# A change to a kernel

A Trainium2 kernel in raw Bass. Each change is traced through the code before it is run; then its result is given, and at the end why.

## The kernel

This version passes the check below. Parts that the changes do not touch are left out, as marked.

~~~python
from contextlib import ExitStack
import concourse.bass as bass
from concourse import mybir
F32 = mybir.dt.float32
F16 = mybir.dt.float16
I32 = mybir.dt.int32
U32 = mybir.dt.uint32
ACT = mybir.ActivationFunctionType
ALU = mybir.AluOpType
AX = mybir.AxisListType.X
P = 128
D = 256
C = D // P
HEADS, HD = 16, 16
MAGIC = 1.5 * 2.0 ** 23
# ... lines 16 to 22 left out
        self.sem, self.start = sem, start
def gated_flamingo(nc, a, out):
    T = a["x"].shape[0]
    NT = T // P
# ... lines 27 to 32 left out
    EG = 2 * EI
# ... lines 34 to 39 left out
    E = (a["gu0"].shape[0], a["gu1"].shape[0])
    TOPK = (2, 4)
    NG = tuple(((T * TOPK[l] + E[l] * (P - 1)) // P + 1) // 2 for l in range(2))
    NS = tuple(2 * n for n in NG)
# ... lines 44 to 46 left out
    ys = [nc.dram_tensor(f"slot_table_{l}", [NS[l] * P, D], F32, kind="Internal").ap() for l in range(2)]
    with ExitStack() as ctx:
        def sb(name, shape, dt=F32):
            return ctx.enter_context(nc.sbuf_tensor("sb_" + name, shape, dt))
        def sem(name):
            return ctx.enter_context(nc.semaphore(name))
        PS = ctx.enter_context(nc.psum_tensor("PS", [P, 8, 512], F32))
        x_sb = sb("x_sb", [P, NT, D])
        idf = sb("idf", [P, P])
        idh = sb("idh", [P, P], F16)
        ones_h = sb("ones_h", [P, P], F16)
        tri = sb("tri", [P, P], F16)
# ... lines 59 to 61 left out
        io = sb("io", [P, IO], F16)
        rid = sb("rid", [P, NT])
        pio = sb("pio", [P, 1])
        mhalf = sb("mhalf", [P, NT])
        wa0 = sb("wa0", [P, 2, C, 5 * D], F16)
        wqp = sb("wqp", [P, 2, C, 2 * D], F16)
        wkv = sb("wkv", [P, 2, C, 2 * D], F16)
        rw = [sb(f"rw{l}", [P, 2, C, E[l] + 1], F16) for l in range(2)]
        ctxT = sb("ctxT_hl", [P, 2, C, CTX], F16)
        EXP_COLS = 16 * (2 * C * EG + 2 * 2 * D)
        region = sb("region", [P, EXP_COLS], F16)
# ... lines 73 to 78 left out
        sgu = sb("sgu", [P, 2, C, SG], F16)
        sdn = sb("sdn", [P, 2, SFULL + 1, D], F16)
        stg = sb("stg", [P, 4, 2 * EG])
        xnT = sb("xnT", [P, 2, C, T], F16)
# ... lines 83 to 86 left out
        Vi = sb("Vi", [P, KT, D], F16)
        zero = Vi[:, :, :].rearrange("p t d -> p (t d)").bitcast(F32)
        sv = sb("sv", [P, C])
        svw = sb("svw", [P, C])
        brow = sb("brow", [1, 3, 2, D], F16)
# ... lines 92 to 101 left out
        rstd = sb("rstd", [P, NT])
        wk1 = sb("wk1", [P, 4, 512])
        wkh = sb("wkh", [P, 8, 512], F16)
        w0_as_f32 = wa0[:, :, :, :].rearrange("p h c n -> p (h c n)").bitcast(F32)
        xn32 = xnT[:, :, :, :].rearrange("p h c t -> p (h c t)").bitcast(F32)
        low32 = reg32[:, 6144:half // 2].rearrange("p (r n) -> p r n", n=512)
        lg = sb("lg", [P, NT, 17])
        bgh = lg[0:1, :, :].rearrange("p t e -> p (t e)")[:, 0:D].bitcast(F16).rearrange("p (h n) -> p h n", h=2)
        bg = reg32[0:1, 5700:5700 + D]
        ex = sb("ex", [P, NT, 16])
        order = sb("order", [P, 16])
        selm = sb("selm", [P, NT + 1, 16], F16)
        slotv = sb("slotv", [P, NT, 16])
        sm = sb("sm", [P, 16, 16])
        slotk = sb("slotk", [P, 4, NT], F16)
        slotc = sb("slotc", [P, 4, NT], F16)
        slotm = sb("slotm", [P, 4, NT], F16)
        ids = sb("ids", [P, max(NS)], U32)
        place = sb("place", [P, 4, NT], U32)
        idf32 = w0_as_f32[:, 2400:2400 + max(NS)]
# ... lines 122 to 127 stand in the diff
        phase = sem("phase")
        const_ready = sem("const_ready")
        ld_x = sem("ld_x"); ld_ctx = sem("ld_ctx"); ld_w0 = sem("ld_w0"); ld_w1 = sem("ld_w1")
        ld_small = sem("ld_small"); ld_rw = sem("ld_rw")
        hi_done = sem("hi_done"); lo_done = sem("lo_done")
        tg_ready = sem("tg_ready")
        stg_loaded = [sem(f"stg_loaded{i}") for i in range(4)]
        stg_loaded1 = [sem(f"stg_loaded1_{i}") for i in range(4)]
        stg_split = [sem(f"stg_split{i}") for i in range(4)]
# ... lines 137 to 142 stand in the diff
        block = ctx.enter_context(nc.Block())
        def steps(eng, total, unroll, lead, tail, fn):
            rounds = (total - lead - tail) // unroll
            for s in range(lead):
                fn(0, s)
            if rounds > 0:
                with eng.Fori(0, rounds) as i:
                    for s in range(unroll):
                        fn(i * unroll, lead + s)
            for s in range(lead + rounds * unroll, total):
                fn(0, s)
        def at_least(eng, s, base, n):
            if isinstance(base, int) and base + n <= 0:
                return
            assert isinstance(base, int) or n > 0, "a wait on a register's value has to be positive"
            if isinstance(s, Count):
                s, n = s.sem, n + s.start
            if isinstance(base, int):
                if base + n > 0:
                    eng.wait_ge(s, base + n)
            else:
                eng.wait_ge(s, base + n)
# ... lines 165 to 235 left out
        r_rows = both("r_rows", TOPK[0])
        r_list = both("r_list", 1)
        r_numbers = both("r_numbers", 1)
        r_ids = both("r_ids", 1)
        r_place = both("r_place", 1)
        r_tiles = both("r_tiles", 1)
        stored = both("stored", 16 * (NT // 2))
        wstored = both("wstored", 32)
        s_gu = both("s_gu", NSH)
        s_silu = both("s_silu", NSH)
        s_h = both("s_h", NSH)
        s_hh = both("s_hh", NSH)
        s_hl = both("s_hl", NSH)
        s_d = both("s_d", NSH)
        s_accr = both("s_accr", BLK)
        e_xT = both("e_xT", NG[0])
        e_xh = both("e_xh", NG[0])
        e_xl = both("e_xl", NG[0])
        e_gu = both("e_gu", NG[0])
        e_silu = both("e_silu", NG[0])
        e_h = both("e_h", NG[0])
        e_hT = both("e_hT", NG[0])
        e_hh = both("e_hh", NG[0])
        e_hl = both("e_hl", NG[0])
# ... lines 260 to 266 stand in the diff
        c_used = both("c_used", NT)
        xnf_flat = xnf[:, :, :].rearrange("p t d -> p (t d)")
        xg = [xnf_flat[:, 0:2 * XR * PK[l]].rearrange("p (r d) -> p r d", d=PK[l]) for l in range(2)]
        onehot_r = xnf_flat.bitcast(F16).rearrange("p (k r t) -> p k r t", k=4, t=NT)
        onehot_c = [w0_as_f32.bitcast(F16)[:, 0:TOPK[l] * NT * NS[l]].rearrange("p (k j t) -> p k j t", k=TOPK[l], t=NT)
                    for l in range(2)]
        numbers = [w.rearrange("p (r t) -> p r t", t=NT) for w in
# ... lines 274 to 281 stand in the diff
            r = t * P + (P if t >= NT // 2 else 0)
            return ap[r:r + n * P, cols].rearrange("(n p) d -> p n d", p=P)
        LIST_STEP = tuple(2 * k + 4 for k in TOPK)
        FIRST_STEPS = tuple(max(HALF + 2, n + 1) for n in LIST_STEP)
        def route_pe(pe, l):
            n = E[l] + 1
            for j in range(NT // 2 + 1):
                if j < NT // 2:
                    at_least(pe, r_xn[l], 0, j + 1)
                    at_least(pe, r_xd[l], 0, j + 1)
                    at_least(pe, r_xl[l], 0, j - 1)
                    for c in range(C):
                        for i in range(2):
                            last = nc.tensor.transpose(PS[:, j % 2, c * TB + i * P:c * TB + (i + 1) * P],
                                                       xnf[:, 2 * j + i, c * P:(c + 1) * P], idf[:, :])
                    last.then_inc(r_xT[l].sem, 1)
                if j >= 1:
                    at_least(pe, r_xl[l], 0, j)
                    at_least(pe, r_lgc[l], 0, j - 2)
                    for i in range(2):
                        t = 2 * (j - 1) + i
# ... lines 303 to 305 left out
        def counts_pe(pe, l):
            at_least(pe, r_sel[l], 0, 1)
            cnt = PS[:, 6, 0:(NT + 1) * E[l]]
            nc.tensor.matmul(cnt, tri[:, :], selm[:, :, 0:E[l]], start=True, stop=False, skip_group_check=True)
            for t in range(NT):
                last = nc.tensor.matmul(PS[:, 6, (t + 1) * E[l]:(NT + 1) * E[l]], ones_h[:, :],
                                        selm[:, t:t + 1, 0:E[l]].broadcast_to([P, NT - t, E[l]]),
                                        start=False, stop=(t == NT - 1), skip_group_check=True)
            last.then_inc(r_count[l].sem, 1)
        def list_pe(pe, l, k):
            at_least(pe, r_rows[l], 0, k + 1)
            for t in range(NT):
                last = nc.tensor.matmul(PS[:, 7, k * NS[l]:(k + 1) * NS[l]], onehot_r[:, k, :, t], onehot_c[l][:, k, :, t],
                                        start=(k == 0 and t == 0), stop=(t == NT - 1), skip_group_check=True)
            if k == TOPK[l] - 1:
                last.then_inc(r_list[l].sem, 1)
        def tiles_pe(pe, l):
            at_least(pe, r_past[l], 0, 1)
            nc.tensor.matmul(PS[:, 6, 288:288 + NS[l]], tile_e[:, :], idh[:, 0:NS[l]], start=True, stop=True,
                             skip_group_check=True).then_inc(r_texp[l].sem, 1)
# ... lines 326 to 362 left out
        def choose_dve(dve, l, k):
            n, M = E[l], NT * E[l]
            hot = w0_as_f32[:, 0:TOPK[l] * M].rearrange("p (k t e) -> p k t e", k=TOPK[l], e=n)
# ... lines 366 to 369 left out
            nc.vector.tensor_reduce(sm[:, 0, :], src, AX, ALU.max)
# ... lines 371 to 377 left out
            nc.vector.tensor_reduce(sm[:, 8, :], tied, AX, ALU.max)
# ... lines 379 to 382 left out
            if k == TOPK[l] - 1:
                dve.drain()
                nc.vector.tensor_scalar(selm[:, 0:NT, 0:n], left, -1.5e38, None, ALU.is_lt).then_inc(r_sel[l].sem, 1)
        def weights_dve(dve, l):
# ... lines 387 to 390 left out
            if l == 1:
                nc.vector.tensor_reduce(sm[:, 2, :], w, AX, ALU.add)
# ... lines 393 to 396 left out
            if l == 0:
                nc.vector.tensor_reduce(sm[:, 2, :], w, AX, ALU.add)
# ... lines 399 to 406 left out
        def bases_dve(dve, l):
# ... lines 408 to 413 left out
            nc.vector.tensor_scalar(sm[:, 3, 0:n], sm[:, 3, 0:n], MAGIC, -MAGIC, ALU.add, ALU.add)
# ... lines 415 to 417 left out
            nc.vector.tensor_reduce(sm[:, 4, 0:n], pre, AX, ALU.add)
# ... lines 419 to 426 left out
            nc.vector.tensor_reduce(ve[:, 0:1], sm[:, 7, 0:n], AX, ALU.add)
            dve.drain()
            nc.vector.tensor_scalar(tile_e[:, :], ones_h[:, :], ve[:, 0:1], float(n - 1), ALU.mult, ALU.min).then_inc(r_past[l].sem, 1)
        def tiles_dve(dve, l):
            at_least(dve, r_texp[l], 0, 1)
            found = PS[:, 6, 288:288 + NS[l]]
            nc.vector.tensor_copy(texp[:, 0:NS[l]], found[0:1, :]).then_inc(r_tiles[l].sem, 1)
            nc.vector.tensor_copy(texpf[:, 0:NS[l]], found)
        def slots_dve(dve, l):
            n, M, k_ = E[l], NT * E[l], TOPK[l]
# ... lines 437 to 439 left out
            within, tile_, token = slotk[:, 0:k_, :], slotc[:, 0:k_, :], slotm[:, 0:k_, :]
# ... lines 441 to 444 left out
            nc.vector.tensor_reduce(s_, prod, AX, ALU.add)
            dve.drain()
            nc.vector.tensor_copy(place[:, 0:k_, :], s_).then_inc(r_place[l].sem, 1)
            nc.vector.tensor_scalar(c_, s_, 1 / P, 0.5 / P - 0.5, ALU.mult, ALU.add)
            dve.drain()
            nc.vector.tensor_scalar(tile_, c_, MAGIC, -MAGIC, ALU.add, ALU.add)
# ... lines 451 to 455 left out
        def rows_dve(dve, l, k):
            if k == 0:
                at_least(dve, stored[l], 0, 16 * (NT // 2))
                at_least(dve, r_numbers[l], 0, 1)
                dve.drain()
            def of_tokens(w, n):
                return w[:, k:k + 1, :].broadcast_to([P, n, NT])
            nc.vector.tensor_tensor(onehot_c[l][:, k], numbers[l][:, 0:NS[l], :], of_tokens(slotc, NS[l]), ALU.is_equal)
            nc.vector.tensor_tensor(onehot_r[:, k], numbers[l], of_tokens(slotk, P), ALU.is_equal)
            dve.drain()
            nc.vector.tensor_tensor(onehot_c[l][:, k], onehot_c[l][:, k], of_tokens(slotm, NS[l]), ALU.mult)\
                .then_inc(r_rows[l].sem, 1)
        def list_dve(dve, l):
            k_, n = TOPK[l], NS[l]
            found = PS[:, 7, 0:k_ * n].rearrange("p (k j) -> p k j", k=k_)
            at_least(dve, r_list[l], 0, 1)
            nc.vector.tensor_reduce(idf32[:, 0:n], found.rearrange("p k j -> p j k"), AX, ALU.add)
            dve.drain()
            nc.vector.tensor_scalar(idf32[:, 0:n], idf32[:, 0:n], pio[:, 0:1], None, ALU.add)
            dve.drain()
# ... lines 476 to 481 stand in the diff
                choose_dve(dve, l, s)
            elif s == k_:
                weights_dve(dve, l)
            elif s == k_ + 1:
                bases_dve(dve, l)
            elif s == k_ + 2:
                slots_dve(dve, l)
            elif k_ + 3 <= s < 2 * k_ + 3:
                rows_dve(dve, l, s - k_ - 3)
            elif s == LIST_STEP[l] - 1:
                tiles_dve(dve, l)
            elif s == LIST_STEP[l]:
                list_dve(dve, l)
        def route_part_pe(pe, l, s):
            k_ = TOPK[l]
            if s == k_ + 1:
                counts_pe(pe, l)
            elif s == k_ + 3:
                tiles_pe(pe, l)
            elif k_ + 4 <= s < 2 * k_ + 4:
                list_pe(pe, l, s - k_ - 4)
        def table_dma(sp, l):
            for j in range(NT // 2):
                at_least(sp, r_xn[l], 0, j + 1)
                at_least(sp, r_xd[l], 0, j + 1)
                sp.dma_start(token_rows(xw[l], 2 * j, 2, slice(0, D)), xnf[:, 2 * j:2 * j + 2, :]).then_inc(stored[l].sem, 16)
            at_least(sp, r_wd[l], 0, 1)
            for i in range(2):
                t = i * NT // 2
                sp.dma_start(token_rows(xw[l], t, NT // 2, slice(D, PK[l])), ex[:, t:t + NT // 2, 0:E[l]])\
# ... lines 512 to 517 stand in the diff
                sp.dma_start(ys[l][2 * g * P:(2 * g + 2) * P, :].rearrange("(n p) d -> p n d", p=P),
                             yb[g % 2].rearrange("p (n d) -> p n d", n=2)).then_inc(e_st[l][g % 2].sem, 16)
                if l == 0 and g % 3 == 1 and g // 3 < LOOP_ITEMS:
                    load_item(sp, FIRST_ITEMS + 4 + g // 3)
        def out_dma(sp):
            for t in range(NT):
                at_least(sp, c_used[1], 0, t + 1)
                at_least(sp, s_accr[1], 0, t // 4 + 1)
                sp.dma_start(out.rearrange("(t p) d -> t p d", p=P)[t], x_sb[:, t, :]).then_inc(out_done, 16)
        def ffn_pool(pl, l):
            def gather(g):
                at_least(pl, e_h[l], 0, g + 1 - XR)
                for n in range(2):
                    nc.gpsimd.indirect_dma_start(xg[l][:, 2 * (g % XR) + n, :], None, xw[l][:, :],
                                                 bass.IndirectOffsetOnAxis(ap=ids[:, 2 * g + n:2 * g + n + 1], axis=0))\
                        .then_inc(e_ld[l][g % XR].sem, 16)
            if l == 0:
                split_items(pl, 0, FIRST_ITEMS)
            at_least(pl, r_ids[l], 0, 1)
            at_least(pl, stored[l], 0, 16 * (NT // 2))
            at_least(pl, wstored[l], 0, 32)
            pl.wait_ge(zeroed[l], 16)
            for g in range(NG[l]):
                gather(g)
# ... lines 542 to 551 stand in the diff
            for k in range(TOPK[l]):
                nc.gpsimd.indirect_dma_start(yr[l][r][:, k, :], None, ys[l][:, :],
                                             bass.IndirectOffsetOnAxis(ap=place[:, k, t:t + 1], axis=0))\
                    .then_inc(c_ld[l][r].sem, 16)
        def ffn_pe(pe, l):
            def shared_gate_up(s):
                u, k, b = s % 2, s % KSH, s // KSH
                at_least(pe, s_h[l], 0, s - 1)
                for h in range(2 if k < SFULL else 1):
                    last = mm3(PS[:, 2 * u + h, :], lambda i, c: sgu[:, i, c, (2 * k + h) * P:(2 * k + h + 1) * P],
                               lambda j, c: xnT[:, j, c, b * 512:(b + 1) * 512])
                last.then_inc(s_gu[l].sem, 1)
            def shared_down(s):
                k, v = s % KSH, s % HR
                r = P if k < SFULL else SREM
                at_least(pe, s_hl[l], 0, s + 1)
                if k == 0:
                    at_least(pe, s_accr[l], 0, s // KSH)
                for i in range(4):
                    for n, (h, j) in enumerate(HL):
                        last = nc.tensor.matmul(PS[:, 4 + i // 2, i % 2 * D:(i % 2 + 1) * D],
                                                wkh[0:r, HR * h + v, i * P:(i + 1) * P],
                                                sdn[0:r, j, k, :], start=(k == 0 and n == 0 and i % 2 == 0),
                                                stop=(k == KSH - 1 and n == 2), skip_group_check=True)
                last.then_inc(s_d[l].sem, 1)
            at_least(pe, r_lgc[l], 0, NT // 2)
            pe.wait_ge(shared_ready[l], 1)
            for s in range(FIRST_STEPS[l]):
                route_part_pe(pe, l, s)
                if s < HALF:
                    shared_gate_up(s)
                if 2 <= s < HALF + 2:
                    shared_down(s - 2)
            pe.wait_ge(experts_ready[l], 1)
            at_least(pe, r_tiles[l], 0, 1)
# ... lines 587 to 592 stand in the diff
                    for c in range(C):
                        last = nc.tensor.transpose(PS[:, 4 + s % 2, (2 * n + c) * P:(2 * n + c + 1) * P],
                                                   xg[l][:, 2 * (s % XR) + n, c * P:(c + 1) * P], idf[:, :])
                last.then_inc(e_xT[l].sem, 1)
            def experts(base, s):
                j = slice(2 * (base + s), 2 * (base + s) + 2) if isinstance(base, int) else bass.ds(base * 2 + 2 * s, 2)
                return nc.values_load_multi_w_load_instructions(
                    texp[0:1, j], [mybir.EngineType.PE], min_val=0, max_val=E[l] - 1,
                    skip_runtime_bounds_check_because="the table's entries are clamped to E - 1 where it is written")[1]
            def group(base, s):
                u = s % 2
                if inside(base, s, 0, NG[l] - 1):
                    transposes(base, s + 1)
                if inside(base, s, 0, NG[l]):
                    e = experts(base, s)
                    at_least(pe, e_xl[l], base, s + 1)
                    for n in range(2):
                        last = mm3(PS[:, 2 * u + n, 0:EG], lambda i, c: wkh[:, 2 * u + i, (2 * n + c) * P:(2 * n + c + 1) * P],
                                   lambda h, c: GU[l][:, bass.ds(e[n], 1), h, c, :].rearrange("p o n -> p (o n)"))
                    last.then_inc(e_gu[l].sem, 1)
                at_least(pe, e_hl[l], base, s - 1)
                if inside(base, s, 1, NG[l] + 1):
                    at_least(pe, e_h[l], base, s)
                    for n in range(2):
                        for c in range(C):
                            last = nc.tensor.transpose(PS[0:EC, 6, (2 * n + c) * P:(2 * n + c + 1) * P],
                                                       wk1[:, 3 - u, n * EI + c * EC:n * EI + (c + 1) * EC], idf[:, :])
                    last.then_inc(e_hT[l].sem, 1)
                if inside(base, s, 2, NG[l] + 2):
# ... lines 622 to 629 left out
            steps(pe, NG[l] + 2, XR, XR, 3, group)
            pe.drain().then_inc(experts_used, 1)
            at_least(pe, e_h[l], 0, NG[l])
# ... lines 633 to 640 left out
        def ffn_act(act, l):
# ... lines 642 to 663 left out
            def group(base, s):
                u = s % 2
                if inside(base, s, 0, NG[l] - 1):
                    high_x(base, s + 1)
                if inside(base, s, 0, NG[l]):
# ... lines 669 to 672 left out
                if inside(base, s, 1, NG[l] + 1):
# ... lines 674 to 677 left out
            steps(act, NG[l] + 1, 2, 4, 2, group)
            at_least(act, e_d[l], 0, NG[l])
# ... lines 680 to 686 left out
        def ffn_dve(dve, l):
# ... lines 688 to 696 left out
            def combine(t):
                r = t % CR[l]
                at_least(dve, c_ld[l][r], 0, 16 * TOPK[l] * (t // CR[l] + 1))
                y = yr[l][r]
                if l == 1:
                    nc.vector.tensor_tensor(y[:, 0:2, :], y[:, 0:2, :], y[:, 2:4, :], ALU.add)
                for k in range(2):
                    dve.drain()
                    last = nc.vector.scalar_tensor_tensor(x_sb[:, t, :], y[:, k, :], tga[:, l:l + 1],
                                                          x_sb[:, t, :], ALU.mult, ALU.add)
                last.then_inc(c_used[l].sem, 1)
# ... lines 708 to 730 left out
            def low_x(base, s):
# ... lines 732 to 736 left out
                nc.vector.tensor_tensor(wtmp[v][:, :, 0:n_], xg[l][:, r:r + 2, D:D + n_], expert_of[l][:, j, :], ALU.mult)
                dve.drain()
                nc.vector.tensor_reduce(wv[v], wtmp[v][:, :, 0:n_], AX, ALU.add)
                dve.drain()
            def group(base, s):
                u = s % 2
                if inside(base, s, 0, NG[l] - 1):
                    low_x(base, s + 1)
                if inside(base, s, 0, NG[l]):
                    at_least(dve, e_silu[l], base, s + 1)
                    for n in range(2):
                        last = nc.vector.scalar_tensor_tensor(wk1[:, 2 + u, n * EI:(n + 1) * EI], PS[:, 2 * u + n, EI:EG],
                                                              wv[u][:, n:n + 1], wk1[:, u, n * EI:(n + 1) * EI],
                                                              ALU.mult, ALU.mult)
                    last.then_inc(e_h[l].sem, 1)
                if inside(base, s, 1, NG[l] + 1):
                    at_least(dve, e_hh[l], base, s)
                    nc.vector.tensor_tensor(wkh[0:EC, 7 - 2 * u, :], PS[0:EC, 6, :], wkh[0:EC, 6 - 2 * u, :],
                                            ALU.subtract).then_inc(e_hl[l].sem, 1)
                if inside(base, s, 2, NG[l] + 2):
# ... lines 757 to 762 stand in the diff
            for s in range(HALF, NSH + 3):
                i = s - HALF
                if i >= KSH + 2 and (s - 2) % KSH == 0:
                    shared_out((s - 2) // KSH - 1)
                if s < NSH:
                    shared_product(s)
                if l == 0:
                    ahead_dve(dve, i)
                if HALF + 1 <= s < NSH + 1:
# ... lines 772 to 779 stand in the diff
                    if b == 0:
                        stats_end(0, EARLY)
            return combine
        p_v = sem("p_v"); p_vq = sem("p_vq"); p_vT = sem("p_vT"); p_sv = sem("p_sv"); p_wh = sem("p_wh")
        p_k = sem("p_k"); p_kq = sem("p_kq"); p_kT = sem("p_kT"); p_kd = sem("p_kd"); p_kf = sem("p_kf"); p_ks = sem("p_ks")
        q_xn = sem("q_xn"); q_xT = sem("q_xT"); q_xh = sem("q_xh"); q_xl = sem("q_xl"); q_ps = sem("q_ps")
        q_frac = sem("q_frac"); q_int = sem("q_int"); q_T = sem("q_T"); q_ready = sem("q_ready")
        h_qk = sem("h_qk"); h_max = sem("h_max"); h_exp = sem("h_exp"); h_int = sem("h_int"); h_pT = sem("h_pT")
        h_pc_act = sem("h_pc_act"); h_pc_dve = sem("h_pc_dve"); h_pv = sem("h_pv")
        o_norm = sem("o_norm"); o_T = sem("o_T"); o_hi = sem("o_hi"); o_lo = sem("o_lo"); o_y = sem("o_y"); o_x = sem("o_x")
        PAIRS = HEADS // 2
        NQ = NT * PAIRS
        STEPS = NQ + PAIRS + 1
        RB, RB_BITS = 1024.0, float(0x6400)
        ON_ACT = (1,)
        def act_copies(n):
            return n // PAIRS * len(ON_ACT) + sum(1 for p in ON_ACT if p < n % PAIRS)
        def wait_copied(eng, n):
            if act_copies(n) > 0:
                eng.wait_ge(h_pc_act, act_copies(n))
# ... lines 800 to 804 left out
        q_hl = xn32[:, 4 * D:6 * D].bitcast(F16).rearrange("p (h n) -> p h n", h=2)
        small = slotv
        q_ic = xn32[:, 8 * D:16 * D].bitcast(F16).rearrange("p (t n) -> p t n", t=2)[:, :, 0:4 * D]
        q_i = q_ic.rearrange("p t (h i d) -> p t h i d", i=4, d=HD)
        o_n = [xn32[:, u * D:(u + 2) * D] for u in (2, 14)]
        o_hl = xn32[:, 6 * D:8 * D].bitcast(F16).rearrange("p (h n) -> p h n", h=2)
# ... lines 811 to 813 left out
        q_iT = [w.bitcast(F16).rearrange("p (g n) -> p g n", n=P) for w in
# ... lines 815 to 818 left out
        h_p = [e.bitcast(F16)[:, :, ::2] for e in h_e]
        h_T = [wkh[:, 4 + 2 * u:6 + 2 * u].rearrange("p a b -> p (a b)") for u in range(2)]
        k_store = xnf[:, 4:12, :].rearrange("p t d -> p (t d)").bitcast(F16)
        k_rows = [k_store[:, 8 * P * t:8 * P * (t + 1)] for t in range(KT)]
        kf = xnf[:, 12:16, :].rearrange("p t d -> p (t d)")
        def values_pe_products(pe):
            pe.wait_ge(lo_done, 5)
            for m in range(C):
                last = mm3(PS[:, 6 + m, :], lambda i, c: wkv[:, i, c, D + m * P:D + (m + 1) * P],
                           lambda j, c: ctxT[:, j, c, :])
            last.then_inc(p_v, 1)
        v_bank = PS[:, 7, :].bitcast(F16).rearrange("p (m t n) -> p m t n", m=C, t=KT)
        v_rows = [wk1[:, m, 0:CTX // 2].bitcast(F16) for m in range(C)]
        vf = [xnf[:, 8 + 2 * m:10 + 2 * m, :].rearrange("p r d -> p (r d)") for m in range(C)]
        def values_pe_transposes(pe):
            pe.wait_ge(p_vq, 1)
            for m in range(C):
                for t in range(KT):
                    last = nc.tensor.transpose(v_bank[:, m, t], v_rows[m][:, t * P:(t + 1) * P], idh[:, :])
            last.then_inc(p_vT, 1)
        def values_act_weights(act):
            act.wait_ge(p_sv, 1)
            for c in range(C):
                last = nc.scalar.activation(wqp[:, 0, c, D:2 * D], w1v[:, c, 3 * D:4 * D], ACT.Copy,
                                            scale=svw[:, c:c + 1])
# ... lines 844 to 849 stand in the diff
                nc.scalar.activation(Vi[:, :, m * P:(m + 1) * P], v_bank[:, m], ACT.Copy)
        def values_dve_scales(dve):
            dve.wait_ge(p_v, 1)
            for m in range(C):
                nc.vector.tensor_scalar(vf[m], PS[:, 6 + m, :], 1 / SW, bv[:, m:m + 1], ALU.mult, ALU.add)
            dve.drain()
            for m in range(C):
                nc.vector.tensor_reduce(sv[:, m:m + 1], vf[m], AX, ALU.max, apply_absolute_value=True)
            dve.drain()
            nc.vector.tensor_scalar(sv[:, :], sv[:, :], 1 / 127.0, 1e-8, ALU.mult, ALU.max)
            dve.drain()
            nc.vector.tensor_scalar(svw[:, :], sv[:, :], SW * 128.0, None, ALU.mult).then_inc(p_sv, 1)
            nc.vector.reciprocal(sm[:, 7, 0:C], sv[:, :])
        def values_dve_integers(dve):
            dve.drain()
            for m in range(C):
                nc.vector.tensor_scalar(vf[m], vf[m], sm[:, 7, m:m + 1], MAGIC, ALU.mult, ALU.add)
            dve.drain()
            for m in range(C):
                last = nc.vector.tensor_scalar(v_rows[m], vf[m], -MAGIC, None, ALU.add)
            last.then_inc(p_vq, 1)
        def values_dve_weights(dve):
            dve.wait_ge(p_wh, 1)
            for c in range(C):
                nc.vector.scalar_tensor_tensor(wqp[:, 1, c, D:2 * D], w1v[:, c, 3 * D:4 * D], svw[:, c:c + 1],
                                               wqp[:, 0, c, D:2 * D], ALU.mult, ALU.subtract)
        def keys_pe_products(pe, j):
            if j > 0:
                pe.wait_ge(p_kf, j)
            for t in (2 * j, 2 * j + 1):
                bank = PS[:, 7, t % 2 * D:(t % 2 + 1) * D]
                for c in range(C):
                    for n, (i, h) in enumerate(HL):
                        nc.tensor.matmul(bank, ctxT[:, i, c, t * P:(t + 1) * P], wkv[:, h, c, 0:D],
                                         start=(t % 2 == 0 and c == 0 and n == 0), stop=False, skip_group_check=True)
                for h in range(2):
                    last = nc.tensor.matmul(bank, ones_h[0:1, :], brow[0:1, BK, h, :], start=False, stop=(h == 1),
                                            skip_group_check=True)
# ... lines 888 to 891 left out
        def keys_dve_scales(dve, j):
            s_, r_ = sm[:, 8 + 2 * j:10 + 2 * j, :], sm[:, 4 + 2 * j:6 + 2 * j, :]
            dve.wait_ge(p_kf, j + 1)
            nc.vector.tensor_reduce(s_, kf[:, 2 * j * D:2 * (j + 1) * D].rearrange("p (t h d) -> p t h d", h=HEADS, d=HD),
                                    AX, ALU.max, apply_absolute_value=True)
# ... lines 897 to 902 left out
        def keys_pe_transposes(pe, t):
# ... lines 904 to 908 left out
            for g in range(PAIRS):
                last = nc.tensor.transpose(PS[:, 7, :].bitcast(F16)[:, g * P:(g + 1) * P],
                                           k_rows[t][:, g * P:(g + 1) * P], idh[:, :])
            last.then_inc(p_kT, 1)
        def keys_act(act, t):
            act.wait_ge(p_kT, t + 1)
            for i in range(2):
                last = nc.scalar.activation(kT[i][:, :, t * P:(t + 1) * P],
                                            PS[:, 7, i * 256:(i + 1) * 256].bitcast(F16)
# ... lines 918 to 925 left out
        def queries_pe(pe, G):
# ... lines 927 to 929 left out
            for n in range(4):
                last = nc.tensor.transpose(q_bank[:, n * P:(n + 1) * P], q_row[:, n * P:(n + 1) * P], idf[:, :])
            last.then_inc(q_xT, 1)
        def query_products(pe, G, j):
            at_least(pe, q_xl, 0, G + 1)
            out_ = q_bank[:, j * D:(j + 1) * D]
            mm3(out_, lambda i, c: q_hl[:, i, (2 * j + c) * P:(2 * j + c + 1) * P],
                lambda i, c: wqp[:, i, c, 0:D], more=True)
# ... lines 938 to 940 left out
        def query_transposes(pe, t):
# ... lines 942 to 944 left out
            for g in range(PAIRS):
                last = nc.tensor.transpose(q_bank.bitcast(F16)[:, g * P:(g + 1) * P],
                                           q_ic[:, t % 2, g * P:(g + 1) * P], idh[:, :])
# ... lines 948 to 952 left out
        def query_copies(act, t):
            at_least(act, q_T, 0, t + 1)
            at_least(act, h_qk, 0, 2 * (t - 2) * PAIRS)
            nc.scalar.activation(q_iT[t % 3].rearrange("p g n -> p (g n)"), q_bank.bitcast(F16),
# ... lines 957 to 961 left out
        def query_fractions(dve, G):
# ... lines 963 to 965 left out
            nc.vector.tensor_reduce(q_s, q4, AX, ALU.max, apply_absolute_value=True)
# ... lines 967 to 973 left out
        def ahead_pe(pe, i):
            if i == 8:
                at_least(pe, e_y[0], 0, NG[0])
# ... lines 977 to 1004 left out
        def attn1_pe(pe):
# ... lines 1006 to 1014 left out
            def values(s):
                u = s % 2
                wait_copied(pe, s - 1)
                bank = PS[:, 4 + u, :].bitcast(F16)
                for h in range(2):
                    at_least(pe, h_int, 0, 2 * s + h + 1)
                    for k in range(KT):
                        last = nc.tensor.transpose(bank[:, (h * KT + k) * P:(h * KT + k + 1) * P],
                                                   h_p[s % NE][:, h, k * P:(k + 1) * P], idh[:, :])
# ... lines 1024 to 1036 left out
            def output_transposes(o):
# ... lines 1038 to 1040 left out
                for n in range(4):
                    last = nc.tensor.transpose(q_bank[:, n * P:(n + 1) * P], o_n[o % 2][:, n * P:(n + 1) * P], idf[:, :])
                last.then_inc(o_T, 1)
            def project(o, j):
                at_least(pe, o_lo, 0, o + 1)
                out_ = q_bank[:, j * D:(j + 1) * D]
                mm3(out_, lambda i, c: o_hl[:, i, (2 * j + c) * P:(2 * j + c + 1) * P],
                    lambda i, c: wqp[:, i, c, D:2 * D], more=True)
# ... lines 1049 to 1053 left out
            for s in range(STEPS):
# ... lines 1055 to 1066 left out
                if G is not None:
                    queries_pe(pe, G)
                for j in range(2):
                    G = query_step(s, 4 + j)
                    if G is not None:
                        query_products(pe, G, j)
                    G = query_step(s, 10 + 2 * j)
                    if G is not None:
                        query_transposes(pe, 2 * G + j)
                o = output_step(s, 13, 4)
                if o is not None:
                    output_transposes(o)
                for j in range(2):
                    o = output_step(s, 15 + j, 6)
                    if o is not None:
                        project(o, j)
            meet(pe, 3)
        def attn1_act(act):
# ... lines 1085 to 1092 left out
            def copies(s):
                at_least(act, h_pT, 0, s + 1)
                at_least(act, h_pv, 0, s - 1)
                nc.scalar.activation(h_T[s % 2], PS[:, 4 + s % 2, :].bitcast(F16), ACT.Copy, bias=-RB).then_inc(h_pc_act, 1)
# ... lines 1097 to 1102 left out
            for s in range(STEPS):
# ... lines 1104 to 1111 left out
                if G is not None:
                    queries_act(act, G)
                for j in range(2):
                    G = query_step(s, 11 + 2 * j)
                    if G is not None:
                        query_copies(act, 2 * G + j)
                o = output_step(s, 14, 4)
                if o is not None:
                    output_high(o)
            meet(act, 3)
        def attn1_dve(dve, combine):
            def maxima(s):
                u = s % 2
                for h in range(2):
                    at_least(dve, h_qk, 0, 2 * s + h + 1)
                    at_least(dve, h_exp, 0, 2 * (s - 2) + h + 1)
                    nc.vector.tensor_reduce(h_nb[u][:, h:h + 1], PS[:, 2 * u + h, :], AX, ALU.max, negate=True).then_inc(h_max, 1)
            def copies(s):
                at_least(dve, h_pT, 0, s + 1)
                at_least(dve, h_pv, 0, s - 1)
                nc.vector.tensor_scalar(h_T[s % 2], PS[:, 4 + s % 2, :].bitcast(F16), -RB, None, ALU.add).then_inc(h_pc_dve, 1)
# ... lines 1133 to 1149 left out
            for s in range(STEPS):
                t, pair = s // PAIRS, s % PAIRS
                G = query_step(s, 5)
                if G is not None:
                    queries_low(dve, G)
                o = output_step(s, 16, 5)
                if o is not None:
                    output_low(o)
                o = output_step(s, 18, 7)
                if o is not None:
# ... lines 1160 to 1162 left out
                if s < 2:
                    for n in range(LATE // 2):
                        combine(NT - LATE + s * LATE // 2 + n)
# ... lines 1166 to 1175 left out
                if G is not None:
                    query_fractions(dve, G)
                o = output_step(s, 18, 8)
                if o is not None:
# ... lines 1180 to 1201 left out
        def staged(n):
            rows, src = items[n][:2]
            _, c_, w_ = src.shape
            return stg[0:rows, n % 4, 0:c_ * w_].rearrange("p (c n) -> p c n", n=w_)
# ... lines 1206 to 1234 left out
        def _(sp):
# ... lines 1236 to 1254 left out
            def load(slot, rounds, src, cols, rows=P):
                at_least(sp, stg_split[slot], *rounds)
                sp.dma_start(stg[0:rows, slot, 0:cols].rearrange("p (c n) -> p c n", n=src.shape[-1]), src)\
# ... lines 1258 to 1286 left out
        def split_on_pool(pl, slot, seen, cols, hi, lo, rows=P):
            pl.wait_ge(stg_loaded[slot], seen)
            w = stg[0:rows, slot, 0:cols]
# ... lines 1290 to 1319 left out
        def keys_pool(pl, j):
# ... lines 1321 to 1330 left out
            nc.gpsimd.tensor_scalar(k2, k2, 1.0, MAGIC, ALU.mult, ALU.add)
            pl.drain()
            nc.gpsimd.tensor_scalar(k2, k2, 1.0, -MAGIC, ALU.mult, ALU.add)
# ... lines 1334 to 1351 left out
        def query_integers(pl, t):
# ... lines 1353 to 1356 left out
            nc.gpsimd.tensor_scalar(qt, qt, 0.25 / SW, MAGIC, ALU.mult, ALU.add)
            pl.drain()
            nc.gpsimd.tensor_scalar(qt, qt, 1.0, -MAGIC, ALU.mult, ALU.add)
# ... lines 1360 to 1370 left out
        def ahead_pool(pl, inverse_deviation):
            stored_rows(pl, 0)
# ... lines 1373 to 1390 left out
        def attn1_pool(pl, inverse_deviation):
            def integers(s):
                for h in range(2):
                    at_least(pl, h_exp, 0, 2 * s + h + 1)
                    nc.gpsimd.tensor_scalar(h_e[s % NE][:, h], h_e[s % NE][:, h], 255.0, MAGIC + RB_BITS,
                                            ALU.mult, ALU.add).then_inc(h_int, 1)
            parts = 3 * BEFORE_KEYS
            for s in range(NQ):
# ... lines 1399 to 1401 left out
                if all(query_step(s, j) is None for j in (0, 8, 9, 10, 11)) and parts < 3 * len(items):
# ... lines 1403 to 1405 left out
                if G is not None:
# ... lines 1407 to 1409 left out
                for j in range(2):
                    G = query_step(s, 8 + 2 * j)
                    if G is not None:
                        query_integers(pl, 2 * G + j)
                    G = query_step(s, 9 + 2 * j)
                    if G is not None:
                        query_parts(pl, 2 * G + j)
        @block.gpsimd
        def _(pl):
            nc.gpsimd.memset(zero[:, :], 0.0).then_inc(const_ready, 1)
            nc.gpsimd.memset(mhalf[:, :], -0.5)
            nc.gpsimd.memset(idf[:, :], 0.0)
# ... lines 1422 to 1425 left out
            whole = xnf[:, NT - 1, :].bitcast(I32)
# ... lines 1427 to 1432 left out
            nc.gpsimd.affine_select(out=idf[:, :], in_=idf[:, :], compare_op=ALU.not_equal, fill=1.0, base=0,
# ... lines 1434 to 1449 left out
            nc.gpsimd.tensor_copy(idh[:, :], idf[:, :])
            pl.drain().then_inc(const_ready, 1)
            pl.wait_ge(ld_small, 112)
            nc.gpsimd.tensor_scalar(bg[:, :], bg[:, :], SW, 0.0, ALU.mult, ALU.add)
            nc.gpsimd.tensor_scalar(brow32, brow32, SW, 0.0, ALU.mult, ALU.add)
            pl.drain()
            nc.gpsimd.tensor_copy(bgh[:, 0, :], bg[:, :])
            nc.gpsimd.tensor_copy(brow[:, :, 0, :], brow32)
            pl.drain()
            nc.gpsimd.tensor_tensor(bgh[:, 1, :], bg[:, :], bgh[:, 0, :], ALU.subtract)
            nc.gpsimd.tensor_tensor(brow[:, :, 1, :], brow32, brow[:, :, 0, :], ALU.subtract)
            pl.drain().then_inc(rows_ready, 1)
            def inverse_deviation(n, first=0, end=NT):
                pl.wait_ge(stats_ready, n + 1)
                nc.gpsimd.tensor_tensor(rstd[:, first:end], ve[:, first:end], mhalf[:, first:end],
                                        ALU.pow).then_inc(rstd_ready, 1)
            inverse_deviation(0)
            split_layer0(pl)
            inverse_deviation(1)
            split_experts0(pl, E[0] - 2, E[0])
            ffn_pool(pl, 0)
            ahead_pool(pl, inverse_deviation)
# ... lines 1472 to 1479 stand in the diff
            act.wait_ge(ld_ctx, 16)
            nc.scalar.activation(ctxT[:, 0].rearrange("p c n -> p (c n)"), ctxf, ACT.Copy).then_inc(hi_done, 1)
            act.wait_ge(ld_w0, 16)
            for cols in W0_PARTS:
                nc.scalar.activation(wa0[:, 0, :, cols], w0v[:, :, cols], ACT.Copy, scale=SW).then_inc(hi_done, 1)
            def high_w1():
                act.wait_ge(ld_w1, 16)
                nc.scalar.activation(wqp[:, 0, :, 0:D], w1v[:, :, 0:D], ACT.Copy, scale=SW)
                nc.scalar.activation(wkv[:, 0, :, :], w1v[:, :, D:3 * D], ACT.Copy, scale=SW).then_inc(hi_done, 1)
                act.wait_ge(ld_rw, 32)
                for l in range(2):
                    nc.scalar.activation(rw[l][:, 0].rearrange("p c n -> p (c n)"), rwf[l], ACT.Copy, scale=SW).then_inc(hi_done, 1)
                act.wait_ge(ld_small, 112)
                nc.scalar.activation(tg[:, :], g4[:, :], ACT.Tanh).then_inc(tg_ready, 1)
            for t in range(KT + 1):
                u = t % 2
                if t < KT:
                    act.wait_ge(kv_ps, t + 1)
                    if t >= 2:
                        act.wait_ge(sum_ps, t - 1)
# ... lines 1500 to 1565 left out
        def _(dve):
# ... lines 1567 to 1573 left out
            def low_w1():
                dve.wait_ge(hi_done, 5)
                nc.vector.scalar_tensor_tensor(wqp[:, 1, :, 0:D], w1v[:, :, 0:D], SW, wqp[:, 0, :, 0:D],
# ... lines 1577 to 1678 left out
            combine = ffn_dve(dve, 0)
            attn1_dve(dve, combine)
# ... lines 1681 to 1683 left out
        def _(pe):
# ... lines 1685 to 1715 left out
            def tokens(base, s):
                at_least(pe, a_xn, base, s + 1)
                at_least(pe, a_xl, base, s)
                for i in range(2):
                    for c in range(C):
                        last = nc.tensor.transpose(PS[:, 0, c * TB + i * P:c * TB + (i + 1) * P],
                                                   xnf[:, 2 * (s % 2) + i, c * P:(c + 1) * P], idf[:, :])
# ... lines 1723 to 1729 left out
            def batch(s):
# ... lines 1731 to 1758 left out
                if 2 <= s < NB + 2:
                    at_least(pe, a_og, 0, s - 1)
                    at_least(pe, a_ogl, 0, s - 2)
                    for i in range(2):
                        for c in range(C):
                            last = nc.tensor.transpose(PS[:, 5, c * TB + i * P:c * TB + (i + 1) * P],
                                                       la_og[:, i * D + c * P:i * D + (c + 1) * P], idf[:, :])
# ... lines 1766 to 1827 left out
~~~

## The check

Each version is built for the chip and then run in the instruction-level simulator with its race detector on. The run must end, and the outputs must be finite and agree with the reference within bounds. A version can fail by a data race, a semaphore race, a deadlock, NaN or inf, wrong values, a read of memory that it has not written, or a refusal by the build. The simulator fills memory that was never written with NaN and refuses most reads of bytes that still belong to an earlier tile.

## Change 1, to the kernel above

~~~diff
--- before.py
+++ after.py
@@ -122,6 +122,11 @@
         bst2 = sb("bst2", [P, 2, 2, 16])
         tga = sb("tga", [P, 2])
         sgate = sb("sgate", [P, NT])
+        last_t = sb("last_t", [P, NT])
+        last_c = sb("last_c", [P, 1], F16)
+        lastf = sb("lastf", [1, 2, NT])
+        lasti = sb("lasti", [1, 2, NT], I32)
+        last_seen = sb("last_seen", [1, 2])
         texp = sb("texp", [1, max(NS)], I32)
         tile_e = sb("tile_e", [P, P], F16)
         texpf = sb("texpf", [P, max(NS)])
@@ -137,6 +142,7 @@
         shared_ready = [sem(f"shared_ready{l}") for l in range(2)]
         experts_ready = [sem(f"experts_ready{l}") for l in range(2)]
         shared_used = sem("shared_used"); experts_used = sem("experts_used")
+        zeroed_y = sem("zeroed_y")
         zeroed = [sem(f"zeroed{l}") for l in range(2)]
         stats_ready = sem("stats_ready"); rstd_ready = sem("rstd_ready")
         out_done = sem("out_done")
@@ -260,7 +266,7 @@
         e_d = both("e_d", NG[0])
         e_y = both("e_y", NG[0])
         XR = 4
-        CR = (4, 2)
+        CR = (4, 4)
         e_ld = list(zip(*(both(f"e_ld{u}", 32 * len(range(u, NG[0], XR))) for u in range(XR))))
         e_st = list(zip(*(both(f"e_st{u}", 16 * len(range(u, NG[0], 2))) for u in range(2))))
         c_ld = list(zip(*(both(f"c_ld{r}", 16 * TOPK[0] * len(range(r, NT, CR[0]))) for r in range(max(CR)))))
@@ -274,8 +280,13 @@
                    (region[:, half - 5120:half - 5120 + P * NT], ctxT[:, :, :, :].rearrange("p h c n -> p (h c n)"))]
         yb = [w0_as_f32[:, 512 * u:512 * (u + 1)] for u in range(2)]
         expert_of = [w0_as_f32[:, 1024:1024 + NS[l] * E[l]].rearrange("p (j e) -> p j e", e=E[l]) for l in range(2)]
-        yr = [[xnf_flat[:, r * TOPK[l] * D:(r + 1) * TOPK[l] * D].rearrange("p (k d) -> p k d", d=D) for r in range(CR[l])]
-              for l in range(2)]
+        stg_flat = stg[:, :, :].rearrange("p s n -> p (s n)")
+        wqp32 = wqp[:, :, :, :].rearrange("p h c n -> p (h c n)").bitcast(F32)
+        rows_at = ([xnf_flat[:, r * 2 * D:(r + 1) * 2 * D] for r in range(CR[0])],
+                   [stg_flat[:, 0:4 * D], stg_flat[:, 4 * D:8 * D], wqp32, xnf_flat[:, 12 * D:16 * D]])
+        yr = [[w.rearrange("p (k d) -> p k d", d=D) for w in rows_at[l]] for l in range(2)]
+        last_found = sem("last_found"); last_turned = sem("last_turned"); last_column = sem("last_column")
+        last_row = sem("last_row"); last_ready = sem("last_ready")
         wv = [sm[:, 12 + u, 0:2] for u in range(2)]
         wtmp = [bst2[:, u, :, :] for u in range(2)]
         def token_rows(ap, t, n, cols):
@@ -476,6 +487,28 @@
             nc.vector.tensor_copy(ids[:, 0:n], idf32[:, 0:n]).then_inc(r_ids[l].sem, 1)
             nc.vector.tensor_tensor(expert_of[l], bc(texpf[:, 0:n], E[l]),
                                     io[:, 0:E[l]].unsqueeze(1).broadcast_to([P, n, E[l]]), ALU.is_equal)
+            if l == 1:
+                last_slots_dve(dve, 0)
+        def last_slots_dve(dve, step):
+            if step == 0:
+                nc.vector.tensor_reduce(last_t[:, :], slotc[:, 0:TOPK[1], :].rearrange("p k t -> p t k"), AX, ALU.max)\
+                    .then_inc(last_found, 1)
+            if step == 1:
+                dve.wait_ge(last_turned, 1)
+                nc.vector.tensor_reduce(last_c[0:NT, :], PS[0:NT, 6, 384:384 + P], AX, ALU.max).then_inc(last_column, 1)
+                dve.wait_ge(last_row, 1)
+                for u in range(2):
+                    nc.vector.tensor_scalar(lastf[:, u, :], PS[0:1, 7, 384:384 + NT], 0.25, -0.375 - 0.5 * u, ALU.mult, ALU.add)
+                dve.drain()
+                nc.vector.tensor_scalar(lastf[:, :, :], lastf[:, :, :], MAGIC, -MAGIC, ALU.add, ALU.add)
+                dve.drain()
+                nc.vector.tensor_scalar(lasti[:, :, :], lastf[:, :, :], 0.0, 16.0, ALU.max, ALU.mult).then_inc(last_ready, 1)
+        def last_slots_pe(pe):
+            pe.wait_ge(last_found, 1)
+            nc.tensor.transpose(PS[0:NT, 6, 384:384 + P], last_t[:, :], idf[:, :]).then_inc(last_turned, 1)
+            pe.wait_ge(last_column, 1)
+            nc.tensor.matmul(PS[0:1, 7, 384:384 + NT], last_c[0:NT, :], idh[0:NT, 0:NT], start=True, stop=True,
+                             skip_group_check=True).then_inc(last_row, 1)
         def route_part_dve(dve, l, s):
             k_ = TOPK[l]
             if s < k_:
@@ -512,6 +545,9 @@
                     .then_inc(wstored[l].sem, 16)
         def zero_fill(sp, l):
             sp.dma_start(xw[l][T // 2:T // 2 + P, :], zero[:, 0:PK[l]]).then_inc(zeroed[l], 16)
+            if l == 1:
+                for n in range(NS[1]):
+                    sp.dma_start(ys[1][n * P:(n + 1) * P, :], zero[:, 0:D]).then_inc(zeroed_y, 16)
         def rows_dma(sp, l):
             for g in range(NG[l]):
                 at_least(sp, e_y[l], 0, g + 1)
@@ -542,10 +578,20 @@
                 n = g - 2
                 if l == 0 and n >= 0 and n // 3 < LOOP_ITEMS:
                     split_part(pl, FIRST_ITEMS + n // 3, n % 3)
-        def stored_rows(pl, l):
-            at_least(pl, r_place[l], 0, 1)
+        def stored_rows(pl, l, t=None):
+            if t is None:
+                at_least(pl, r_place[l], 0, 1)
+                for u in range(2):
+                    at_least(pl, e_st[l][u], 0, 16 * len(range(u, NG[l], 2)))
+                return
+            if t == 0:
+                at_least(pl, r_place[l], 0, 1)
+                pl.wait_ge(last_ready, 1)
+            past = [nc.gpsimd.value_load(lasti[0:1, u, t:t + 1], min_val=0, max_val=8 * NG[l] - 16) for u in range(2)]
             for u in range(2):
-                at_least(pl, e_st[l][u], 0, 16 * len(range(u, NG[l], 2)))
+                at_least(pl, e_st[l][u], past[u], 16)
+                nc.gpsimd.tensor_tensor(last_seen[0:1, u:u + 1], mhalf[0:1, 0:1], mhalf[0:1, 0:1], ALU.add)
+            pl.drain()
         def gather_rows(pl, l, t):
             r = t % CR[l]
             at_least(pl, c_used[l], 0, t + 1 - CR[l])
@@ -587,6 +633,8 @@
             at_least(pe, s_h[l], 0, HALF)
             at_least(pe, s_accr[l], 0, HALF // KSH)
             at_least(pe, r_ids[l], 0, 1)
+            if l == 1:
+                last_slots_pe(pe)
             def transposes(base, s):
                 at_least(pe, e_ld[l][s % XR], base * 8, 32 * (s // XR + 1))
                 for n in range(2):
@@ -757,6 +805,8 @@
                     at_least(dve, e_d[l], base, s - 1)
                     at_least(dve, e_st[l][u], base * 8, 16 * ((s - 2) // 2))
                     nc.vector.tensor_copy(yb[u], PS[:, 7, :]).then_inc(e_y[l].sem, 1)
+            if l == 1:
+                last_slots_dve(dve, 1)
             dve.drain()
             low_x(0, 0)
             steps(dve, NG[l] + 2, XR, XR, 3, group)
@@ -772,8 +822,8 @@
                     shared_low(s - 1)
                 if l == 0 and 1 <= i < 1 + NT - LATE:
                     combine(i - 1)
-                if l == 1 and 2 <= i < 2 + NT:
-                    combine(i - 2)
+                if l == 1 and i < NT:
+                    combine(i)
                 if l == 0 and i in STATS_STEPS:
                     b = STATS_STEPS.index(i)
                     stats(*range(4 * b, 4 * b + 4))
@@ -844,6 +894,7 @@
             last.then_inc(p_wh, 1)
         def values_act_copies(act):
             act.wait_ge(p_vT, 1)
+            act.wait_ge(zeroed_y, 16 * NS[1])
             for l in range(2):
                 act.wait_ge(zeroed[l], 16)
             for m in range(C):
@@ -1472,8 +1523,9 @@
             attn1_pool(pl, inverse_deviation)
             inverse_deviation(4)
             ffn_pool(pl, 1)
-            stored_rows(pl, 1)
+            pl.wait_ge(zeroed_y, 16 * NS[1])
             for t in range(NT):
+                stored_rows(pl, 1, t)
                 gather_rows(pl, 1, t)
         @block.scalar
         def _(act):
~~~

### Trace

1. Hunks in order.
   - New SBUF tiles `last_t`, `last_c`, `lastf`, `lasti`, `last_seen`; new semaphore `zeroed_y`.
   - `CR` goes from (4, 2) to (4, 4).
   - `yr[1]` moves to two `stg` halves, `wqp32`, and `xnf_flat` columns 12D to 16D. Five more semaphores.
   - `last_slots_dve` and `last_slots_pe` use bank 6 and bank 7, columns 384 on.
   - `zero_fill(sp, 1)` also zeroes `ys[1]`.
   - `stored_rows` takes `t` and waits on `e_st` by a loaded register.
   - PE calls its new part after `r_ids`; DVE calls step 1 before `low_x(0, 0)`.
   - `combine(i - 2)` becomes `combine(i)` for layer 1.
   - `values_act_copies` waits on `zeroed_y`.
   - Pool calls `stored_rows` for each token tile.

2. Sizes. `kf` at tiles 12:16 and the last row source at 12D:16D fit NT = 16. `onehot_c` needs 4·16·NS[1] F16 elements in `wa0`, which holds 2·2·5D = 5120, so NS[1] is at most 80. With E[1] = 16: (8192 + 2032)//128 = 79, NG = 40, NS = 80, an exact fit. With E[1] = 8, NG = 36. The exact value of E is not printed.

3. Is the arithmetic of the wait right? `slotc` holds a tile number in 0..NS-1, since `rows_dve` compares it with `numbers[l][:, 0:NS[l], :]`. For tile = 2g + b, u = 0 gives round(g/2 + b/4 - 0.375). g = 0 gives -0.375 or -0.125, so 0; g = 1 gives 0.125 or 0.375, so 0; g = 39 gives 19.125 or 19.375, so 19. Counted from layer 1's start, the wait is 16·(g//2 + 1), the count of even stores up to g. For u = 1, g = 0 gives -1, clamped to 0, hence a wait for group 1, which is only later than needed. g = 1 gives 0; g = 2 gives 0; g = 39 gives 19, a wait of 320, all twenty odd stores. No value lies on a rounding tie.

4. `max_val=8 * NG[l] - 16`: for NG = 40 this is 304 = 16·19, exactly the largest value. It would be too small for an odd NG; 40 and 36 are even.

5. Can an intermediate wait on `e_st[1][u]` be met by a later store? Sharing one semaphore between DMAs in flight is the danger that the Trainium skill's DMA page describes. DVE does `at_least(dve, e_st[l][u], base * 8, 16 * ((s - 2) // 2))` before it rewrites `yb[u]`, and SP issues the next store of that parity only after `e_y`. So one store per semaphore is in flight, and 16k means that k stores have landed.

6. The transposed chain. `last_t` is [128, 16] F32; the transpose puts [16, 128] in bank 6, columns 384:512. Counts occupy at most 272 columns and the tile table 288:368, so the columns are apart. The reduce gives `last_c[0:16]`; the matmul contracts 16 partitions with `idh[0:16, 0:16]` and yields [1, 16]. Numbers up to 79 are exact in F16. The reduce is a max, not an add, so F16 accumulates nothing.

7. Bank collisions. DVE reads bank 6 for `texpf` and bank 7 for `idf32` before the reduction carrying `last_found`; PE waits on that. The DVE read of bank 6 precedes `last_column`, and PE writes bank 7 after it. PE next writes bank 6 for group 0 after `e_h` reaches 1, which DVE gives after step 1. Bank 7 in group 2 lies behind `e_hl`, also after step 1. The accumulation bits that `start=True` clears belong to finished groups. Both drains stand between dependent writes of `lastf` and the write of `lasti`.

8. Does DVE waiting on `last_turned` close a cycle? PE must first pass `experts_ready[1]`, `s_h`, `s_accr` for the first half and `r_ids`, which come from before DVE step 1 or from loads. ACT and Pool only begin on gathers. Pool's wait on `last_ready` comes after its own gathers, when step 1 is long past. The last stores need DVE's `e_y`, given in the expert loop before any `combine`. No cycle.

9. New homes of `yr[1]`. `xg[1]` ends at 8·(256 + 16) = 2176 if PK = 272, below 3072 = 12D. `stg` has 8·EG columns against 8D; the shapes of `stg` and `PS[:, .., 0:EG]` agree with EG of at least 256, but the line that sets `EI` is left out. `wqp32` is 1024 columns = 4D. Former readers: the splits of `stg` precede `shared_ready[1]`, which precedes `last_turned` and so `last_ready`. PE's projections with `wqp` precede its layer 1 routing. `onehot_r` readers precede `r_list`, then `r_ids`. All lie before the first gather.

10. Reuse: with `CR[1]` = 4, gather t waits `c_used` for t - 3, so tile 4 waits until tile 0 is combined. `c_ld` bases use CR[0] = 4, unchanged.

11. `combine(i)` lies two steps earlier. Does it meet `shared_out` on one `x_sb` tile with no drain? The old range needs 3·KSH + 3 of at least 18, so KSH is at least 5, and `shared_out(1)` runs at i = KSH + 2. Layer 0 already runs `combine(i - 1)` a step before it, over tile 6 when KSH = 6 and its LATE bound allows it. The body of `shared_out` is left out, so its drains are not settled.

12. Zero fill: 80 DMAs of 16 give 1280, and both waits use `16 * NS[1]`. The source is `Vi`; its writer now waits for all of them. Are layer 1 stores behind the zeros? ACT waits in `values_act_copies`, then its layer 1 work leads through `e_xT`/`e_gu` to `e_y`, on which SP waits. Pool waits directly. Ordered.

13. Pool's read: `value_load` follows `last_ready` at t = 0. The dummy adds write `last_seen` from `mhalf`, legal SBUF operands on Pool. Thirty-two loads use registers; PE's unrolled `experts` takes two per call in both layers in the same manner.

14. The remaining question: the gather names `ys[l][:, :]` while later groups are still storing. Real rows read for tile t are all at groups up to its maximum, so bytes do not overlap. A checker that counts the whole table as read would report a race. The rows addressed are always stored first. The Trainium skill does not say how such a read is counted.

15. Space grows by roughly 330 bytes per partition plus padding; the total cannot be formed.

16. Weighing: no printed line yields a wrong value, a cycle or an overlap in bytes actually touched. The riskiest access is the early gather from `ys[1]`, closed by `at_least(pl, e_st[l][u], past[u], 16)` for the addressed rows. A pass is expected; a race report over the whole table is the chief alternative.

Verdict before the run: it passes the check (chance of passing: 60 in 100).

### Result

The version passed the check.

## Why change 1 passed

A near version failed with a data race:

~~~text
RaceCondition: Single-core race (core 0)
WRITE(sb_Vi) without proper synchronization with prior op READ(sb_Vi) that updates zeroed_y to 1280, but this WRITE only waited on zeroed_y >= 0. The prior op is SDMA packets on HWDGE queue of SP (qSPDynamicHW) engines 0,1,2,3,4,5,6,7,8,9,10,11,12,13,14,15 (#94 on engine 0).
Prior Instruction I-147 :  SP DMACopy out=[dt.float32@slot_table_1_set+2588672:[[256, 128], [1, 256]]] in=[dt.float32@sb_Vi_set:[[512, 128], [1, 256]]] queue=qSPDynamicHW mode=Copy oob_is_err=True cce_op=AluOpType.bypass single_packet=False ant_dge_precooked=True  update:S[zeroed_y]+=16
[cut]
~~~

From that version to this one:

~~~diff
--- before.py
+++ after.py
@@ -895,4 +895,5 @@
         def values_act_copies(act):
             act.wait_ge(p_vT, 1)
+            act.wait_ge(zeroed_y, 16 * NS[1])
             for l in range(2):
                 act.wait_ge(zeroed[l], 16)
~~~

The zero fill reads `zero`, an F32 view of `Vi`. The same bytes later receive layer 1's value integers from ScalarE in `values_act_copies`. `zero_fill(sp, 1)` now queues `NS[1]` more DMAs that read them, so the old waits on `zeroed[l]` no longer cover every reader. The line that keeps this right is `act.wait_ge(zeroed_y, 16 * NS[1])`.

The near version lacks only that line. Its message names READ(sb_Vi) by SP DMACopy I-147, which updates `zeroed_y` to 1280, against a WRITE that waited on `zeroed_y >= 0`. 1280 is 16·80, and offset 2588672 is 79·128·256, so this is the fill of the last tile. The writing instruction is cut from the message; of the printed code, the copies into `Vi` in `values_act_copies` are the likely one.

The deciding rule is in the message and the Trainium skill's DMA page: only the full semaphore count shows that the transfers have finished, and issue order on SP does not. Waits on `zeroed[l]` cover other DMAs.

The early gathers from `ys[1]` are the other risk. They hold through `at_least(pl, e_st[l][u], past[u], 16)`: at tile 79 both loaded values are 16·19 = 304, giving waits of 320 counted from layer 1's start, all twenty stores of each parity. Pool also waits for 1280 first.

The trace in hindsight. Step 12 decided it: it names `Vi` as the source of the zeros, counts 80 DMAs of 16 as 1280, and says the writer now waits for all of them. Step 16 named the early gather as the riskiest access; the near run shows the sharper one was the write of `Vi`, which step 12 had closed.

The message's 1280 settles NS[1] = 80, which step 2 left open. The pass settles step 14's doubt for this checker: no race was reported between the gather over `ys` and later stores. Steps 9 and 11 rested on left-out lines, for earlier users of `stg` and `wqp` and for the body of `shared_out`, as did step 12's place of the ACT wait; a simulator pass does not settle these on the chip.

To carry over. When a change adds DMAs that read a buffer whose bytes are later reused under another name, check that the next writer is ordered after the new DMAs' reads, for example by its own wait, or another engine's wait and signals, for the full count of their own semaphore, and not only after the older transfers.
